# A change to a kernel

A Trainium2 kernel in raw Bass. Each change is traced through the code before it is run; then its result is given, and at the end why.

## The inputs

From the reference program:

~~~python
kernel_name = 'mk_audio_tower_d1_tok_aud1d768_r4_552327'
~~~

The reference program's inputs, by name, type and shape:

~~~text
x: float32 [4, 120000]
L0_tok_cw0: float32 [128, 1, 10]
L0_tok_cb0: float32 [128]
L0_tok_gw0: float32 [128]
L0_tok_gb0: float32 [128]
L0_tok_cw1: float32 [128, 128, 3]
L0_tok_cb1: float32 [128]
L0_tok_gw1: float32 [128]
L0_tok_gb1: float32 [128]
L0_tok_cw2: float32 [128, 128, 3]
L0_tok_cb2: float32 [128]
L0_tok_gw2: float32 [128]
L0_tok_gb2: float32 [128]
L0_tok_cw3: float32 [128, 128, 3]
L0_tok_cb3: float32 [128]
L0_tok_gw3: float32 [128]
L0_tok_gb3: float32 [128]
L0_tok_cw4: float32 [128, 128, 3]
L0_tok_cb4: float32 [128]
L0_tok_gw4: float32 [128]
L0_tok_gb4: float32 [128]
L0_tok_cw5: float32 [128, 128, 2]
L0_tok_cb5: float32 [128]
L0_tok_gw5: float32 [128]
L0_tok_gb5: float32 [128]
L0_tok_pw: float32 [192, 128]
L0_tok_pb: float32 [192]
L0_attn_W_qkv: float32 [192, 576]
L0_attn_W_proj: float32 [192, 192]
L0_attn_b_proj: float32 [192]
L0_attn_proj_mat: float32 [44, 16]
L0_ffn_w_fc: float32 [768, 192]
L0_ffn_b_fc: float32 [768]
L0_ffn_w_proj: float32 [192, 768]
L0_ffn_b_proj: float32 [192]
L0_ffn_alpha_e: float32 [3]
L0_ffn_alpha_r: float32 [3]
~~~

## The kernel

This version passes the check below. Parts that the changes do not touch are left out, as marked.

~~~python
import math
from contextlib import ExitStack
import numpy as np
import concourse.bass as bass
from concourse import mybir
ALU = mybir.AluOpType
ACT = mybir.ActivationFunctionType
AX_X = mybir.AxisListType.X
F32 = mybir.dt.float32
F16 = mybir.dt.float16
I32 = mybir.dt.int32
GELU = ACT.Gelu_apprx_tanh
B = 4
L = 120000
C = 128
P = 125
SP = L // P
K0, S0 = 10, 5
ROWS = [SP // S0 >> n for n in range(6)]
VALID = [P * r - 1 for r in ROWS]
XW = SP + S0
CH = 4
CS = CH * S0
CW = CS + S0
NCH = SP // CS
TK = 4 * CW
UR = 8
UC = UR * P
OC = UC // 2
TAPS = [K0, 3, 3, 3, 3, 2]
EPS = 1e-5
BUFR = UR + 2
PL = BUFR * P
R = ROWS[5]
E = 192
E1 = E - C
HEADS, HD, M = 12, 16, 44
FE = HEADS * M
FA = 8 * M
GR = HEADS // 2
VW = HD + 1
HID = 768
HT = HID // C
HALF = R * P // 2
NORM = 1.0 / math.sqrt(math.sqrt(HD))
RATIO = 1.0 / math.sqrt(M)
FEPS = 1e-4
EMBEDS, RATIOS = (96, 144, 192), (2, 3, 4)
SEG = ((0, 96), (96, 144), (144, 192))
class Slot:
    def __init__(self, stream, layer, batch, j, rows=UR, final=False):
        self.stream, self.layer, self.batch, self.j, self.rows, self.final = stream, layer, batch, j, rows, final
        self.par = j % 2
def plan():
    slots, loops = [], []
    def a(b, j):
        return Slot("A", 1, b, j)
    def layer_b(n, b):
        return [Slot("B", n, b, j) for j in range(ROWS[n - 1] // UR)] + [Slot("B", n, b, ROWS[n - 1] // UR, final=True)]
    def a_end(b):
        return Slot("A", 1, b, ROWS[0] // UR, final=True)
    def loop(body, times):
        first = len(slots)
        for i in range(times):
            slots.extend(body(i))
        size = (len(slots) - first) // times
        if times > 3:
            loops.append((first + size, size, times - 2))
# ... lines 69 to 87 left out
def number(slots):
# ... lines 89 to 94 left out
        u.before, u.after, u.gn, u.tail, u.tails, u.ends, u.need_halo = [], [], None, 0, [], None, 0
# ... lines 96 to 102 left out
    lead = slots[:2]
# ... lines 104 to 107 left out
        at = u.c - 2
# ... lines 109 to 120 left out
    by = {"A": [u for u in slots if u.stream == "A"], "B": [u for u in slots if u.stream == "B"]}
    for st in by.values():
        units = [u for u in st if not u.final]
        for n, u in enumerate(units):
# ... lines 125 to 133 left out
            u.nxt_g = u.nxt.g + 1 if u.nxt is not None else 0
            u.l0_wait = units[n - 2].g + 1 if u.stream == "A" and n >= 2 else 0
    issued = len(lead)
    for u in slots:
# ... lines 138 to 198 left out
def take(eng, slots, loops, work):
    s = 0
    spans = {first: (size, times) for first, size, times in loops}
    while s < len(slots):
# ... lines 203 to 209 left out
        else:
            t = slots[s]
            work(t, t.before, t.after)
            s += 1
def is_zero(n):
    return isinstance(n, int) and n == 0
def is_low(n, least):
    return isinstance(n, int) and n < least
def needs(t, p):
    return not t.final and t.layer == p.layer + 1 and t.batch == p.batch and t.head
def audio_tower(nc, x, w, par, t_in, out):
    slots, loops = plan()
    lead, n_gn = number(slots)
    outer, ctx = ExitStack(), ExitStack()
    kept = outer.enter_context(nc.sbuf_tensor("kept", [C, R * FE], F32))
    h5 = kept[:, 0:B * R * P].rearrange("c (b t) -> c b t", b=B)
    sb = lambda name, shape, dt=F32: ctx.enter_context(nc.sbuf_tensor(name, shape, dt))
    psum = lambda name, shape, dt=F32: ctx.enter_context(nc.psum_tensor(name, shape, dt))
    sem = lambda name: ctx.enter_context(nc.semaphore(name))
    y = [None] + [sb(f"y{n}", [C, (ROWS[n] + (n < 5)) * P]) for n in range(1, 6)]
    place = [0]
    def early(words):
        place[0] += words
        return y[1][:, place[0] - words:place[0]]
    wn = [early(C * TAPS[n] if n else K0 + 2) for n in range(6)]
    wn[0] = wn[0][:, 0:K0]
    wh = early(C * 3 // 2).bitcast(F16)
    wl = early(C * 3 // 2).bitcast(F16)
    w0h = sb("w0h", [C, K0], F16)
    w0l = sb("w0l", [C, K0], F16)
    w0pad = sb("w0pad", [C, CH, CW])
    w0pad16 = sb("w0pad16", [C, CH, TK], F16)
    w0T = sb("w0T", [CW, CH, C])
    w0T16 = sb("w0T16", [TK, CH, C], F16)
    wT = [None] + [sb(f"wT{n}", [C, 2, TAPS[n], C], F16) for n in range(1, 6)]
    pars = sb("pars", [C, 6, 3])
    big = sb("big", [C, 6 + B])
# ... lines 247 to 249 left out
    up = sb("up", [C, 6 + B])
    down = sb("down", [C, 6])
    unscale = sb("unscale", [C, 6 + B])
    unscale2 = sb("unscale2", [C, 6])
    ident = sb("ident", [C, C])
    ident16 = sb("ident16", [C, C], F16)
    quad = sb("quad", [C, C])
    ones = sb("ones", [C, C])
    mhalf = sb("mhalf", [C, B])
    x16 = sb("x16", [P, B, XW, 4], F16)
    xlast = sb("xlast", [C, B, S0])
    gram = sb("gram", [CW, B, CW])
    xsum = early(B * CW)[0:P, :].rearrange("p (b s) -> p b s", b=B)
    energy = early(B * CH * CW).rearrange("p (b s) -> p b s", b=B)
    acc = sb("acc", [C, 4, B])
    stat0 = sb("stat0", [C, B, 2])
    x0T = sb("x0T", [TK, 2, NCH, P], F16)
    xs = y[2][0:P, 0:B * XW].rearrange("p (b s) -> p b s", b=B)
# ... lines 268 to 273 left out
    coef0 = sb("coef0", [C, B, 2])
    coef = sb("coef", [C, 6, 2])
    p_l0 = psum("p_l0", [C, 4, 512])
    p_y = psum("p_y", [C, 2, 512])
    p_t = psum("p_t", [C, 512])
    p_m = psum("p_m", [C, 512])
    p_m16 = p_m[:, :].bitcast(F16)
    loaded_x, loaded_w, loaded_p = sem("loaded_x"), [sem(f"loaded_w{n}") for n in range(6)], sem("loaded_p")
    zeroed, halo0 = sem("zeroed"), sem("halo0")
    made_ident, made_quad, made_big = sem("made_ident"), sem("made_quad"), sem("made_big")
    all_big = sem("all_big")
    dve = sem("dve")
    w_split, w_turned, w_kept = sem("w_split"), sem("w_turned"), sem("w_kept")
    g_done, g_kept, u_done = sem("g_done"), sem("g_kept"), sem("u_done")
    x_split = sem("x_split")
    t_mm, t_kept = sem("t_mm"), sem("t_kept")
    l0_done, gelu_done, hi_done, lo_done, halo_done = sem("l0_done"), sem("gelu_done"), sem("hi_done"), sem("lo_done"), sem("halo_done")
    conv_done, evac_done = sem("conv_done"), sem("evac_done")
    gn_stat, gn_group, gn_var, gn_pow, gn_coef = sem("gn_stat"), sem("gn_group"), sem("gn_var"), sem("gn_pow"), sem("gn_coef")
    emb_done = sem("emb_done")
    block = ctx.enter_context(nc.Block())
    def buf(t, parts, ap, off=0):
        row = 1
        for d in t.shape[1:]:
            row *= d
        return bass.AP(t, off, [[row, parts]] + ap)
    def ring_rows(u, plane, row, ap):
        return buf(ring[u.stream], C, ap, off=(u.par * 2 + plane) * PL + row * P)
    def first_row(u):
        return [[P, CH], [CH * P, 2], [1, P]] if u.stream == "A" else [[1, u.rows * P]]
    def split_ap(t, u):
        return buf(t, C, [[2 * P, CH], [P, 2], [1, P]] if u.stream == "A" else [[1, u.rows * P]], off=u.slot_g * UC)
    def y_out(u):
        return y[u.layer][:, bass.ds(u.j * OC, u.size)]
    @block.sync
    def _(sp):
        sp.wait_ge(halo0, 1)
        for b in range(B):
            for p0, p1, n in ((0, 112, XW), (112, P - 1, XW), (P - 1, P, SP)):
                sp.dma_start(xs[p0:p1, b, 0:n], bass.AP(x.tensor, b * L + p0 * SP, [[SP, p1 - p0], [1, n]])).then_inc(loaded_x, 16)
        sp.dma_start(xlast[:, :, :], bass.AP(x.tensor, L - S0, [[0, C], [L, B], [1, S0]])).then_inc(loaded_x, 16)
    @block.gpsimd
    def _(pool):
        pool.memset(ident[:, :], 0.0).then_inc(zeroed, 1)
        pool.memset(ident16[:, :], 0.0).then_inc(zeroed, 1)
        pool.memset(quad[:, :], 0.25).then_inc(zeroed, 1)
        pool.memset(mhalf[:, :], -0.5).then_inc(zeroed, 1)
        for s in "AB":
            pool.memset(ring[s][:, :, :, :], 0.0).then_inc(zeroed, 1)
        pool.wait_ge(zeroed, 6)
        for m in (ident, ident16):
            pool.affine_select(out=m[:, :], in_=m[:, :], compare_op=ALU.not_equal, fill=1.0, base=0,
                               pattern=[[-1, C]], channel_multiplier=1).then_inc(made_ident, 1)
        q = quad[:, :].rearrange("p (g c) -> p g c", c=4)
        pool.affine_select(out=q, in_=q, compare_op=ALU.is_ge, fill=0.0, base=0,
                           pattern=[[-4, 32], [0, 4]], channel_multiplier=1).then_inc(made_quad, 1)
        pool.wait_ge(made_quad, 1)
        pool.affine_select(out=q, in_=q, compare_op=ALU.is_ge, fill=0.0, base=3,
                           pattern=[[4, 32], [0, 4]], channel_multiplier=-1).then_inc(made_quad, 1)
        pool.wait_ge(made_big, 1)
        pool.partition_all_reduce(bigall[:, 6:6 + B], big[:, 6:6 + B], C, bass.bass_isa.ReduceOp.max).then_inc(all_big, 1)
        def power(n, v):
            pool.wait_ge(gn_var, n)
            pool.tensor_tensor(v, v, mhalf[:, 0:v.shape[1]], ALU.pow).then_inc(gn_pow, 1)
        power(1, gs[:, 0:B])
        for t in slots:
            if t.gn is not None:
                power(t.gn + 2, gs[:, 0:1])
    @block.scalar
    def _(act):
        for n in range(6):
            act.dma_start(wn[n][:, :], w[n]).then_inc(loaded_w[n], 16)
        for n in range(6):
            for k in range(3):
                act.dma_start(pars[:, n, k:k + 1], par[n][k].rearrange("(c o) -> c o", o=1)).then_inc(loaded_p, 16)
        for n in range(6):
            act.wait_ge(w_turned, n + 1)
            if n == 0:
                nc.scalar.copy(w0T16[:, :, :], p_m16[0:TK, 0:CH * C].rearrange("p (i c) -> p i c", i=CH)).then_inc(w_kept, 1)
            else:
                nc.scalar.copy(wT[n][:, :, :, :], p_m16[:, 0:2 * TAPS[n] * C]
                         .rearrange("p (s k c) -> p s k c", s=2, k=TAPS[n])).then_inc(w_kept, 1)
        act.wait_ge(w_turned, 7)
        nc.scalar.copy(w0T[:, :, :], p_m[0:CW, 0:CH * C].rearrange("p (i c) -> p i c", i=CH)).then_inc(w_kept, 1)
        def gelu(u):
            if u.head:
                act.wait_ge(gn_coef, u.coef_need)
            if u.stream == "A":
                act.wait_ge(l0_done, u.l0 + 1)
                src = p_l0[:, 2 * u.par:2 * u.par + 2, 0:2 * CH * P // 2]
                cf = coef0[:, u.batch, :]
                dst = buf(geluf, C, [[UC // 2, 2], [1, UC // 2]], off=u.slot_g * UC)
            else:
                src = y[u.layer - 1][:, bass.ds(u.j * UC + P, u.rows * P)]
                cf = coef[:, u.layer - 1, :]
                dst = geluf[:, u.slot_g, 0:u.rows * P]
            if not is_low(u.g, 2):
                act.wait_ge(hi_done, u.g - 1)
                act.wait_ge(lo_done, u.g - 1)
            nc.scalar.activation(dst, src, GELU, bias=cf[:, 1:2], scale=cf[:, 0:1]).then_inc(gelu_done, 1)
            if not is_zero(u.buf_free):
                act.wait_ge(conv_done, u.buf_free)
            if not is_zero(u.halo_read):
                act.wait_ge(halo_done, u.halo_read)
            act.wait_ge(gelu_done, u.g + 1)
            nc.scalar.copy(ring_rows(u, 0, 2, first_row(u)), split_ap(geluf, u)).then_inc(hi_done, 1)
        def result(t):
            act.wait_ge(gn_coef, t.gn + 2)
            nc.scalar.activation(h5[:, t.batch, :], y[5][:, :], GELU, bias=coef[:, 5, 1:2], scale=coef[:, 5, 0:1]).then_inc(emb_done, 1)
        for u in lead:
            gelu(u)
        def work(t, before, after):
            for u in before:
                gelu(u)
            act.wait_ge(conv_done, t.c + 1)
            act.wait_ge(gelu_done, t.read)
            if t.layer == 5 and t.head and t.batch:
                act.wait_ge(emb_done, t.batch)
            nc.scalar.copy(y_out(t), p_y[:, t.bank, 0:t.size]).then_inc(evac_done, 1)
            if t.ends is not None:
                result(t.ends)
            for u in after:
                gelu(u)
        take(act, slots, loops, work)
    @block.vector
    def _(v):
        chain = [0]
        def link(ins):
            chain[0] += 1
            ins.then_inc(dve, 1)
            v.wait_ge(dve, chain[0])
        v.memset(xs[:, :, SP:XW], 0.0).then_inc(halo0, 1)
        v.memset(ones[:, :], 1.0).then_inc(made_ident, 1)
        v.memset(big[:, :], 0.0)
        v.memset(w0pad[:, :, :], 0.0)
        link(v.memset(w0pad16[:, :, :], 0.0))
        for n in range(6):
            v.wait_ge(loaded_w[n], 16)
            v.tensor_reduce(big[:, n:n + 1], wn[n][:, :], AX_X, ALU.max, apply_absolute_value=True)
        v.wait_ge(loaded_x, 16 * (3 * B + 1))
        link(v.tensor_reduce(big[0:P, 6:6 + B], xs, AX_X, ALU.max, apply_absolute_value=True))
        v.tensor_copy(bigall[:, 0:6], big[:, 0:6]).then_inc(made_big, 1)
        v.wait_ge(made_big, 1)
        v.wait_ge(all_big, 1)
        link(v.tensor_scalar(bigall[:, :], bigall[:, :], 1e-30, None, ALU.max))
        link(v.tensor_scalar(pow2[:, :].bitcast(I32), bigall[:, :].bitcast(I32), 0x7F800000, None, ALU.bitwise_and))
        link(v.reciprocal(inv2[:, :], pow2[:, :]))
# ... lines 421 to 427 left out
        link(v.scalar_tensor_tensor(out=w0l[:, :], in0=wn[0][:, :], scalar=up[:, 0:1], in1=w0h[:, :], op0=ALU.mult, op1=ALU.subtract))
        for part, t in ((0, w0h), (1, w0l)):
            for s in range(2):
                v.tensor_copy(buf(w0pad16, C, [[TK + 4 * S0, CH], [4, K0]], off=2 * part + s),
                              buf(t, C, [[0, CH], [1, K0]]))
        v.tensor_copy(buf(w0pad, C, [[CW + S0, CH], [1, K0]]), buf(y[1], C, [[0, CH], [1, K0]])).then_inc(w_split, 1)
        for b in range(B):
            link(v.tensor_scalar(x16[:, b, :, 0], xs[:, b, :], up[0:P, 6 + b:7 + b], None, ALU.mult))
            link(v.scalar_tensor_tensor(out=x16[:, b, :, 1], in0=xs[:, b, :], scalar=up[0:P, 6 + b:7 + b], in1=x16[:, b, :, 0],
                                        op0=ALU.mult, op1=ALU.subtract))
            v.tensor_copy(x16[:, b, :, 2:4].bitcast(I32), x16[:, b, :, 0:2].bitcast(I32)).then_inc(x_split, 1)
            v.tensor_reduce(xsum[:, b, :], buf(y[2], P, [[1, CW], [CS, NCH]], off=b * XW), AX_X, ALU.add).then_inc(x_split, 1)
        for n in range(1, 6):
            w_n = C * TAPS[n]
            if n > 1:
                v.wait_ge(w_turned, n)
            link(v.tensor_scalar(wh[:, 0:w_n], wn[n][:, :], up[:, n:n + 1], None, ALU.mult))
            v.scalar_tensor_tensor(out=wl[:, 0:w_n], in0=wn[n][:, :], scalar=up[:, n:n + 1], in1=wh[:, 0:w_n],
                                   op0=ALU.mult, op1=ALU.subtract).then_inc(w_split, 1)
        v.wait_ge(g_done, 1)
        v.tensor_copy(gram[:, :, :], p_t[0:CW, 0:B * CW].rearrange("p (b s) -> p b s", b=B)).then_inc(g_kept, 1)
        v.wait_ge(u_done, 1)
        for b in range(B):
            last = v.tensor_tensor_reduce(out=energy[:, b, :], in0=w0pad[:, :, :].rearrange("p i s -> p (i s)"), in1=p_y[:, 0, b * CH * CW:(b + 1) * CH * CW],
                                   scale=1.0, scalar=0.0, op0=ALU.mult, op1=ALU.add, accum_out=acc[:, 0, b:b + 1])
        link(last)
        v.wait_ge(u_done, 2)
        for b in range(B):
            v.tensor_tensor_reduce(out=energy[:, b, :].rearrange("p (i s) -> p i s", i=CH), in0=w0pad[:, :, :],
                                   in1=bass.AP(p_m, b * CW, [[512, C], [0, CH], [1, CW]]),
                                   scale=1.0, scalar=0.0, op0=ALU.mult, op1=ALU.add, accum_out=acc[:, 1, b:b + 1])
            last = v.tensor_tensor_reduce(out=xlast[:, b, :], in0=wn[0][:, 0:S0], in1=xlast[:, b, :],
                                          scale=1.0, scalar=0.0, op0=ALU.mult, op1=ALU.add, accum_out=acc[:, 2, b:b + 1])
        link(last)
        link(v.tensor_tensor(acc[:, 3, :], acc[:, 2, :], acc[:, 2, :], ALU.mult))
        v.tensor_tensor(acc[:, 0, :], acc[:, 0, :], acc[:, 3, :], ALU.subtract)
        link(v.tensor_tensor(acc[:, 1, :], acc[:, 1, :], acc[:, 2, :], ALU.subtract))
        v.wait_ge(loaded_p, 16 * 18)
        link(v.tensor_scalar(acc[:, 2, :], acc[:, 1, :], 1.0 / VALID[0], None, ALU.mult))
        link(v.tensor_tensor(acc[:, 3, :], acc[:, 2, :], acc[:, 2, :], ALU.mult))
        link(v.scalar_tensor_tensor(out=acc[:, 3, :], in0=acc[:, 0, :], scalar=1.0 / VALID[0], in1=acc[:, 3, :], op0=ALU.mult, op1=ALU.subtract))
        v.tensor_scalar(stat0[:, :, 0], acc[:, 2, :], pars[:, 0, 0:1], None, ALU.add)
        link(v.tensor_scalar(acc[:, 2, :], acc[:, 2, :], pars[:, 0, 0:1], None, ALU.add))
        link(v.tensor_tensor(acc[:, 2, :], acc[:, 2, :], acc[:, 2, :], ALU.mult))
        v.tensor_tensor(stat0[:, :, 1], acc[:, 2, :], acc[:, 3, :], ALU.add).then_inc(gn_stat, 1)
        def coefs(n, cnt, layer, group, out_scale, out_bias, un):
            a, t, m = gs[:, 0:cnt], gs[:, 4:4 + cnt], gs[:, 8:8 + 2 * cnt]
            mean, square = m[:, 0:2 * cnt:2], m[:, 1:2 * cnt:2]
            v.wait_ge(gn_group, n)
            link(v.tensor_copy(m, group))
            link(v.tensor_tensor(t, mean, mean, ALU.mult))
            link(v.tensor_tensor(t, square, t, ALU.subtract))
            v.tensor_scalar(a, t, 0.0, EPS, ALU.max, ALU.add).then_inc(gn_var, 1)
            v.wait_ge(gn_pow, n)
            link(v.tensor_scalar(a, a, pars[:, layer, 1:2], None, ALU.mult))
            link(v.tensor_tensor(t, mean, a, ALU.mult))
            link(v.tensor_scalar(t, t, -1.0, pars[:, layer, 2:3], ALU.mult, ALU.add))
            v.tensor_tensor(out_scale, a, un, ALU.mult)
            v.scalar_tensor_tensor(out=out_bias, in0=a, scalar=pars[:, layer, 0:1], in1=t, op0=ALU.mult, op1=ALU.add).then_inc(gn_coef, 1)
            v.wait_ge(gn_coef, n)
        coefs(1, B, 0, p_m[:, 128:128 + 2 * B], coef0[:, :, 0], coef0[:, :, 1], unscale[:, 6:6 + B])
        def keep_chunks(k, b):
            v.wait_ge(t_mm, b * NCH // 2 + k + 1)
            v.tensor_copy(buf(x0T, TK, [[1, 2 * P]], off=(b % 2) * NCH * P + k * 2 * P), p_t[0:TK, 0:2 * P]).then_inc(t_kept, 1)
        with v.Fori(0, NCH // 2) as k:
            keep_chunks(k, 0)
        def low(u):
            v.wait_ge(hi_done, u.g + 1)
            v.wait_ge(gelu_done, u.g + 1)
            nc.vector.tensor_tensor(ring_rows(u, 1, 2, first_row(u)), split_ap(geluf, u),
                                    ring_rows(u, 0, 2, first_row(u)), ALU.subtract).then_inc(lo_done, 1)
            if u.head and u.layer != 5:
                v.wait_ge(lo_done, u.g + 1)
                if u.all_before:
                    v.wait_ge(conv_done, u.all_before)
                src = ring[u.stream]
                nc.vector.tensor_copy(wrap[u.stream][:, :, :], buf(src, C, [[PL, 2], [1, P]], off=u.par * 2 * PL + 2 * P))
                nc.vector.tensor_copy(buf(src, C, [[PL, 2], [1, 2 * P]], off=(1 - u.par) * 2 * PL),
                                      buf(src, C, [[PL, 2], [1, 2 * P]], off=u.par * 2 * PL + UR * P)).then_inc(halo_done, 1)
        for u in lead:
            low(u)
        def work(t, before, after):
# ... lines 510 to 513 left out
            for m in t.tails:
# ... lines 515 to 517 left out
                nc.vector.tensor_copy(buf(src, C, [[PL, 2], [1, 2 * P]], off=m.par * 2 * PL),
                                      buf(src, C, [[PL, 2], [1, 2 * P]], off=(1 - m.par) * 2 * PL + UR * P)).then_inc(halo_done, 1)
            v.wait_ge(evac_done, t.c + 1)
            skip = P if (t.head and t.layer != 5) else 0
            size = t.size - (1 if t.last_of_layer else 0)
            stats = nc.vector.bn_stats(bst[t.stream][:, bass.ds(t.j * 6, 6)], y[t.layer][:, bass.ds(t.j * OC + skip, size - skip)])
            if t.gn is not None:
# ... lines 525 to 529 left out
                v.scalar_tensor_tensor(out=gs[:, 1:2], in0=mv[:, 1:2], scalar=unscale2[:, n:n + 1], in1=gs[:, 4:5],
                                       op0=ALU.mult, op1=ALU.add).then_inc(gn_stat, 1)
                coefs(t.gn + 2, 1, n, p_m[:, 0:2], coef[:, n, 0:1], coef[:, n, 1:2], unscale[:, n:n + 1])
            for u in after:
                low(u)
        take(v, slots, loops, work)
    @block.tensor
    def _(pe):
        pe.wait_ge(made_ident, 3)
        pe.wait_ge(w_split, 1)
        for i in range(CH):
            last = pe.transpose(p_m16[0:TK, i * C:(i + 1) * C], w0pad16[:, i, :], ident16[:, :])
        last.then_inc(w_turned, 1)
        for n in range(1, 6):
            pe.wait_ge(w_split, n + 1)
            pe.wait_ge(w_kept, n)
            for s, t in enumerate((wh, wl)):
                for k in range(TAPS[n]):
                    at = (s * TAPS[n] + k) * C
                    last = pe.transpose(p_m16[:, at:at + C], t[:, k:TAPS[n] * C:TAPS[n]], ident16[:, :])
            last.then_inc(w_turned, 1)
        pe.wait_ge(w_kept, 6)
        for i in range(CH):
            last = pe.transpose(p_m[0:CW, i * C:(i + 1) * C], w0pad[:, i, :], ident[:, :])
        last.then_inc(w_turned, 1)
        pe.wait_ge(x_split, 2 * B)
        for b in range(B):
            for c in range(NCH):
                xc = xs[:, b, c * CS:c * CS + CW]
                last = pe.matmul(p_t[0:CW, b * CW:(b + 1) * CW], xc, xc, start=(c == 0), stop=(c == NCH - 1))
        last.then_inc(g_done, 1)
        pe.wait_ge(g_kept, 1)
        pe.wait_ge(w_kept, 7)
        for b in range(B):
            for i in range(CH):
                at = (b * CH + i) * CW
                last = pe.matmul(p_y[:, 0, at:at + CW], w0T[:, i, :], gram[:, b, :], start=True, stop=True)
        last.then_inc(u_done, 1)
        pe.matmul(p_m[:, 0:B * CW], ones[0:P, :], xsum[:, :, :].rearrange("p b s -> p (b s)"), start=True, stop=True).then_inc(u_done, 1)
        pe.wait_ge(gn_stat, 1)
        pe.wait_ge(made_quad, 2)
        pe.matmul(p_m[:, 128:128 + 2 * B], quad[:, :], stat0[:, :, :].rearrange("p b s -> p (b s)"), start=True, stop=True).then_inc(gn_group, 1)
        def turn_chunks(k, b):
            n = b * NCH // 2 + k
            pe.wait_ge(t_kept, n) if not is_zero(n) else None
            for c in range(2):
                last = pe.matmul(p_t[0:TK, c * P:(c + 1) * P],
                                 buf(x16, P, [[1, TK]], off=b * 4 * XW + k * (8 * CS) + c * 4 * CS),
                                 ident16[0:P, 0:P], start=True, stop=True)
            last.then_inc(t_mm, 1)
        turn_chunks(0, 0)
        with pe.Fori(1, NCH // 2) as k:
            turn_chunks(k, 0)
        def first(u):
            pe.wait_ge(t_kept, u.batch * NCH // 2 + u.j + 1)
            if not is_zero(u.l0_wait):
                pe.wait_ge(gelu_done, u.l0_wait)
            for i in range(CH):
                last = pe.matmul(p_l0[:, 2 * u.par + i // 2, (i % 2) * 2 * P:(i % 2 + 1) * 2 * P], w0T16[:, i, :],
                                 buf(x0T, TK, [[1, 2 * P]], off=(u.batch % 2) * NCH * P + u.j * 2 * P), start=True, stop=True)
            last.then_inc(l0_done, 1)
        for u in lead:
            first(u)
        def conv(t):
            n = t.layer
            if not t.final:
                pe.wait_ge(lo_done, t.g + 1)
            if not is_zero(t.need_halo):
                pe.wait_ge(halo_done, t.need_halo)
            if not is_low(t.c, 2):
                pe.wait_ge(evac_done, t.c - 1)
            out = p_y[:, t.bank, 0:t.size]
            if t.final:
                src, q = ring[t.stream], (t.j - 1) % 2
                ops = []
                for k in range(3):
                    for wp, xp in ((0, 0), (0, 1), (1, 0)):
                        if k < 2:
                            rhs, o = buf(src, C, [[1, P]], off=(q * 2 + xp) * PL + (UR + k) * P), p_y[:, t.bank, 0:P]
                        else:
                            rhs, o = wrap[t.stream][:, xp, 1:P], p_y[:, t.bank, 0:P - 1]
                        ops.append((o, wT[n][:, wp, k, :], rhs))
            else:
                half = t.rows // 2
                base = 2 if n == 5 else 0
                ops = [(out, wT[n][:, wp, k, :], ring_rows(t, xp, base + k, [[2 * P, half], [1, P]]))
                       for k in range(TAPS[n]) for wp, xp in ((0, 0), (0, 1), (1, 0))]
            for m, (o, lhs, rhs) in enumerate(ops):
                last = pe.matmul(o, lhs, rhs, start=(m == 0), stop=(m == len(ops) - 1))
            last.then_inc(conv_done, 1)
        def group(t):
            pe.wait_ge(gn_stat, t.gn + 2)
            pe.matmul(p_m[:, 0:2], quad[:, :], gs[:, 0:2], start=True, stop=True).then_inc(gn_group, 1)
        pending = []
        def work(t, before, after):
            for u in before:
                if u.stream == "A":
                    first(u)
            if pending and needs(t, pending[0]):
                group(pending.pop())
            if t.stream == "A" and not t.final and t.batch + 1 < B:
                turn_chunks(t.j, t.batch + 1)
            conv(t)
            if pending:
                group(pending.pop())
            if t.gn is not None:
                pending.append(t)
            for u in after:
# ... lines 638 to 647 left out
    def __init__(self, sem, per, base=0):
        self.sem, self.per, self.base, self.at = sem, per, base, 0
    def wait(self, eng, b, n):
        eng.wait_ge(self.sem, b * self.per + (self.base + n))
def transformer(nc, ctx, h5, kept, w, out):
    sb = lambda name, shape, dt=F32: ctx.enter_context(nc.sbuf_tensor(name, shape, dt))
    sem = lambda name: ctx.enter_context(nc.semaphore(name))
    bank = ctx.enter_context(nc.psum_tensor("bank", [C, 8, 512], F32))
# ... lines 656 to 660 left out
    w0T = [sb("w0Ta", [C, HID]), sb("w0Tb", [E1, HID])]
# ... lines 662 to 679 left out
    ident = sb("identt", [C, C])
# ... lines 681 to 704 left out
    at = sb("at", [P, 2, E])
# ... lines 706 to 716 left out
    T = lambda name, per: Tick(sem(name), per)
# ... lines 718 to 726 left out
    KEY_BANKS, QUERY_BANKS, FORWARD_BANKS = ((2, 4), (3, 5)), ((0, 1), (4, 5)), (2, 3)
    VALUE_BANKS = (6, 7, 0)
    FEATURE_BANKS = ((4, 5), (6, 7), (0, 1))
    part = lambda what, half, *n: [(what, half, t) for t in n]
    BEFORE = part("turn", 0, 0)
    FILL = [part("hidden", 0, 0, 1), part("hidden", 0, 2, 3), part("hidden", 0, 4, 5), part("out", 0, 0, 1, 2),
            part("turn", 1, 0), part("hidden", 1, 0, 1), part("hidden", 1, 2, 3), part("hidden", 1, 4, 5),
            part("out", 1, 0, 1, 2), []]
    def tile_(t, r):
        return t[:, r * P:(r + 1) * P]
    ops = {"pw": (0, 2), "rows": (1, 3), "qkv": (2, 2), "pr": (3, 2), "fc": (4, 1), "w1": (5, 2), "bfc": (6, 1), "alpha": (7, 2), "pm": (8, 1)}
    def loaded(eng, what):
        n, times = ops[what]
        eng.wait_ge(loads[n], 16 * times)
    @block.sync
    def _(sp):
        def load(what, dst, src, slow=False):
            sp.dma_start(dst, src, allow_slow_non_contiguous=slow).then_inc(loads[ops[what][0]], 16)
        load("pw", pwn[0][:, :], w["tok_pw"][0:C, :])
        load("pw", pwn[1][:, :], w["tok_pw"][C:E, :])
        load("pm", pmn[:, :], w["attn_proj_mat"])
        for n, name in enumerate(("tok_pb", "attn_b_proj", "ffn_b_proj")):
            load("rows", rows[:, n, :], bass.AP(w[name].tensor, 0, [[0, P], [1, E]]))
        for n in range(2):
            load("qkv", wqkv[n][:, :], w["attn_W_qkv"][n * C:n * C + (C, E1)[n], :])
            load("pr", wpr[n][:, :], w["attn_W_proj"][n * C:n * C + (C, E1)[n], :])
            load("w1", w1n[n][:, :], w["ffn_w_proj"][n * C:n * C + (C, E1)[n], :])
        load("fc", fcn[:, :, :], w["ffn_w_fc"].rearrange("(t p) e -> p t e", p=C))
        load("bfc", bfc[:, :], w["ffn_b_fc"].rearrange("(t p) -> p t", p=C), slow=True)
        for n, name in enumerate(("ffn_alpha_e", "ffn_alpha_r")):
            load("alpha", alpha[:, 3 * n:3 * n + 3], bass.AP(w[name].tensor, 0, [[0, C], [1, 3]]))
        sp.sem_inc(stored.sem, 32)
        with sp.Fori(0, B) as b:
            y_k.wait(sp, b, R)
            row = b * (E * (R * P - 1))
            sp.dma_start(bass.AP(out.tensor, row, [[R * E, P - 1], [1, R * E]]), osb[0:P - 1, :, :].rearrange("p r e -> p (r e)")).then_inc(stored.sem, 16)
            sp.dma_start(bass.AP(out.tensor, row + (P - 1) * R * E, [[R * E, 1], [1, (R - 1) * E]]),
                         osb[P - 1:P, 0:R - 1, :].rearrange("p r e -> p (r e)")).then_inc(stored.sem, 16)
        sp.wait_ge(stored.sem, 32 * B + 32)
    @block.gpsimd
    def _(pool):
        def step(ins, n):
            ins.then_inc(made, 1)
            pool.wait_ge(made, n)
        pool.memset(ident[:, :], 0.0).then_inc(made, 1)
        pool.memset(spread[:, :, :], 0.0).then_inc(made, 1)
        pool.memset(own[:, :], 1.0).then_inc(made, 1)
        step(pool.memset(kvmask[:, :, :], 1.0), 4)
        pool.iota(hnum_i[:, :], pattern=[[C, HT]], base=0, channel_multiplier=1).then_inc(made, 1)
        pool.affine_select(out=ident[:, :], in_=ident[:, :], compare_op=ALU.not_equal, fill=1.0, base=0,
                           pattern=[[-1, C]], channel_multiplier=1).then_inc(made, 1)
        pool.affine_select(out=spread[:, :, :], in_=spread[:, :, :], compare_op=ALU.not_equal, fill=1.0, base=0,
                           pattern=[[0, 8], [-1, HD]], channel_multiplier=1).then_inc(made, 1)
        pool.affine_select(out=own[:, :], in_=own[:, :], compare_op=ALU.is_ge, fill=0.0, base=0,
                           pattern=[[-HD, 8]], channel_multiplier=1).then_inc(made, 1)
        m = kvmask[:, :, :].rearrange("p g (a v) -> p g a v", a=2)
        step(pool.affine_select(out=m, in_=m, compare_op=ALU.is_ge, fill=0.0, base=0,
                                pattern=[[0, GR], [-M, 2], [0, VW]], channel_multiplier=1), 9)
        pool.affine_select(out=own[:, :], in_=own[:, :], compare_op=ALU.is_ge, fill=0.0, base=HD - 1,
                           pattern=[[HD, 8]], channel_multiplier=-1).then_inc(made, 1)
        pool.affine_select(out=m, in_=m, compare_op=ALU.is_ge, fill=0.0, base=M - 1,
                           pattern=[[0, GR], [M, 2], [0, VW]], channel_multiplier=-1).then_inc(made, 1)
        pool.memset(mhalf[:, :], -0.5).then_inc(made, 1)
        pool.memset(vals[:, :, :], 1.0).then_inc(made, 1)
        pool.memset(kmax[:, :, :], -3e38).then_inc(made, 1)
        pool.memset(feps[:, :], FEPS * RATIO).then_inc(made, 1)
        with pool.Fori(0, B) as b:
            var_t.wait(pool, b, 1)
            pool.tensor_tensor(rs[:, :], rs[:, :], mhalf[:, :], ALU.pow).then_inc(pow_t.sem, 1)
        pool.wait_ge(gmax, 1)
        pool.partition_all_reduce(kmin[:, 1:2], kmin[:, 0:1], C, bass.bass_isa.ReduceOp.max).then_inc(gmax_all, 1)
        with pool.Fori(0, B) as b:
            var2.wait(pool, b, 1)
            pool.tensor_tensor(rs[:, :], rs[:, :], mhalf[:, :], ALU.pow).then_inc(pow2.sem, 1)
    @block.scalar
    def _(act):
        S = nc.scalar
        def turned(b, mm, kept, half, banks):
            mm.wait(act, b, half + 1)
            for n, rowsn in enumerate((C, E1)):
                S.copy(xc[n][:, half * HALF:(half + 1) * HALF], bank[0:rowsn, banks[n], 0:HALF]).then_inc(kept.sem, 1)
        def project(b, mm, kept, banks):
            for half in range(2):
                for n, rowsn in enumerate((C, E1)):
                    mm.wait(act, b, 2 * half + n + 1)
                    src = bank[0:rowsn, banks[half][n], 0:HALF]
                    S.copy(ft[n][:, half * HALF:(half + 1) * HALF], src).then_inc(kept.sem, 1)
                    S.activation(sq[n][:, half * HALF:(half + 1) * HALF], src, ACT.Square).then_inc(kept.sem, 1)
        act.wait_ge(ready, 1)
# ... lines 816 to 820 left out
        def attend(b, first, f):
# ... lines 822 to 825 left out
            for s in range(R + 4):
# ... lines 827 to 839 left out
                if 0 <= s - 3 < R:
                    r = s - 3
                    at_mm.wait(act, b, r + 1)
                    if r >= 2 or not first:
                        pr_mm.wait(act, b, r - 1)
                    S.copy(atT[0][:, r % 2, :], bank[0:C, 6, 0:P]).then_inc(at_k.sem, 1)
                    S.copy(atT[1][:, r % 2, :], bank[0:E1, 6, 128:128 + P]).then_inc(at_k.sem, 1)
                forward(f, FILL[s])
        def forward(f, work):
# ... lines 849 to 866 left out
    def _(v):
        chain = [0]
        body = [None, 0, 0]
        def link(ins):
            ins.then_inc(ch, 1)
            if body[0] is None:
                chain[0] += 1
                v.wait_ge(ch, chain[0])
            else:
                body[1] += 1
                v.wait_ge(ch, body[0] * body[2] + (chain[0] + body[1]))
# ... lines 878 to 916 left out
        v.tensor_copy(w0T[1][:, 0:512], bank[0:E1, 5, :])
        v.tensor_copy(w0T[1][:, 512:768], bank[0:E1, 6, 0:256]).then_inc(twk, 1)
        v.wait_ge(tw, 4)
        for p in range(3):
# ... lines 921 to 939 left out
        def wide(k, n0, n):
            return bass.AP(k[0], k[1] + n0, [[2 * HEADS, P], [1, n], [0, M]])
        def embed(b):
            for q in range(R // 2):
                h_mm.wait(v, b, q + 1)
                last = v.tensor_tensor(res[:, b, 2 * q:2 * q + 2, :], bank[0:P, 1 + q, 0:2 * E].rearrange("p (r e) -> p r e", r=2),
                                       bass.AP(rows, 0, [[3 * E, P], [0, 2], [1, E]]), ALU.add)
            link(last)
            normed(b, lambda r: res[:, b, r, :], var_t, pow_t, xn_t)
# ... lines 949 to 975 left out
        def looped(times, links, work):
            with v.Fori(0, times) as i:
                body[0], body[1], body[2] = i, 0, links
                work(i)
            assert body[1] == links, body[1]
            chain[0] += links * times
            body[0] = None
# ... lines 983 to 1029 left out
        def forward(f, work):
            if f is None:
                return
            for what, half, r in work:
                if what == "out":
                    if half == 0 and r == 0:
                        v.wait_ge(stored.sem, f * 32 + 32)
                    r += 3 * half
                    y_mm.wait(v, f, r + 1)
                    link(v.tensor_tensor(osb[:, r, :], bank[0:P, FORWARD_BANKS[r % 3 % 2], 0:E], rows[:, 2, :], ALU.add))
                    v.tensor_tensor(osb[:, r, :], osb[:, r, :], res[:, f, r, :], ALU.add).then_inc(y_k.sem, 1)
# ... lines 1041 to 1070 left out
        def mm(out, pairs, inc=None):
            for n, (lhs, rhs) in enumerate(pairs):
                last = pe.matmul(out, lhs, rhs, start=(n == 0), stop=(n == len(pairs) - 1))
            if inc:
                last.then_inc(inc.sem, 1)
        def turn(b, need, done, half, banks):
            for k in range(3):
                r = 3 * half + k
                need.wait(pe, b, r + 1)
                pe.transpose(bank[0:C, banks[0], k * P:(k + 1) * P], xn[:, r, 0:C], ident[0:P, 0:P])
                last = pe.transpose(bank[0:E1, banks[1], k * P:(k + 1) * P], xn[:, r, C:E], ident[0:P, 0:P])
            last.then_inc(done.sem, 1)
        def project(src, col, done, banks):
            for half in range(2):
                for n, rn in enumerate((C, E1)):
                    c0 = col + n * C
                    mm(bank[:, banks[half][n], 0:HALF],
                       [(wqkv[k][:, c0:c0 + C], src(k, half)) for k in range(2)], done)
        def features(r, a, c, done):
            mm(bank[0:P, a, 0:FA], [(tile_(ft[0], r), feat[0][:, :, :].rearrange("p h m -> p (h m)"))])
            mm(bank[0:P, a, FA:FA + HEADS], [(tile_(sq[n], r), diag[n][:, :]) for n in range(2)])
            mm(bank[0:P, c, 0:FE - FA], [(tile_(ft[1], r), feat[1][:, :, :].rearrange("p h m -> p (h m)"))], done)
        def embed(b):
            hc.wait(pe, b, 1)
            for q in range(R // 2):
                mm(bank[0:P, 1 + q, 0:E], [(tile_(hcur, 2 * q), pwT[:, :])])
                mm(bank[0:P, 1 + q, E:2 * E], [(tile_(hcur, 2 * q + 1), pwT[:, :])], h_mm)
# ... lines 1098 to 1208 left out
_CONV = [f"L0_tok_{k}{n}" for n in range(6) for k in ("cw", "cb", "gw", "gb")]
_REST = ["tok_pw", "tok_pb", "attn_W_qkv", "attn_W_proj", "attn_b_proj", "attn_proj_mat", "ffn_w_fc", "ffn_b_fc",
         "ffn_w_proj", "ffn_b_proj", "ffn_alpha_e", "ffn_alpha_r"]
def kernel(**inputs):
# ... lines 1213 to 1218 left out
    for name in ["x"] + _CONV + ["L0_" + n for n in _REST]:
# ... lines 1220 to 1223 left out
        args[name] = nc.dram_tensor(f"in_{name}", a.shape, _mybir.dt.from_np(a.dtype), kind="ExternalInput").ap()
    out = nc.dram_tensor("out", (B, R * P - 1, E), _mybir.dt.float32, kind="ExternalOutput").ap()
# ... lines 1226 to 1231 left out
~~~

## The check

Each version is built for the chip and then run in the instruction-level simulator with its race detector on. The run must end, and the outputs must be finite and agree with the reference within bounds. A version can fail by a data race, a semaphore race, a deadlock, NaN or inf, wrong values, a read of memory that it has not written, or a refusal by the build. The simulator fills memory that was never written with NaN and refuses most reads of bytes that still belong to an earlier tile.

## Change 1, to the kernel above

~~~diff
--- before.py
+++ after.py
@@ -233,8 +233,8 @@
         return y[1][:, place[0] - words:place[0]]
     wn = [early(C * TAPS[n] if n else K0 + 2) for n in range(6)]
     wn[0] = wn[0][:, 0:K0]
-    wh = early(C * 3 // 2).bitcast(F16)
-    wl = early(C * 3 // 2).bitcast(F16)
+    wh = [early(C * 3 // 2).bitcast(F16) for _ in range(2)]
+    wl = [early(C * 3 // 2).bitcast(F16) for _ in range(2)]
     w0h = sb("w0h", [C, K0], F16)
     w0l = sb("w0l", [C, K0], F16)
     w0pad = sb("w0pad", [C, CH, CW])
@@ -277,15 +277,15 @@
     p_y = psum("p_y", [C, 2, 512])
     p_t = psum("p_t", [C, 512])
     p_m = psum("p_m", [C, 512])
-    p_m16 = p_m[:, :].bitcast(F16)
-    loaded_x, loaded_w, loaded_p = sem("loaded_x"), [sem(f"loaded_w{n}") for n in range(6)], sem("loaded_p")
+    p_w16 = [p_m[:, :].bitcast(F16), p_l0[:, 3, :].bitcast(F16)]
+    loaded_x, loaded_w, loaded_p, loaded_xl = [sem(f"loaded_x{n}") for n in range(2)], [sem(f"loaded_w{n}") for n in range(6)], sem("loaded_p"), sem("loaded_xl")
     zeroed, halo0 = sem("zeroed"), sem("halo0")
     made_ident, made_quad, made_big = sem("made_ident"), sem("made_quad"), sem("made_big")
     all_big = sem("all_big")
     dve = sem("dve")
     w_split, w_turned, w_kept = sem("w_split"), sem("w_turned"), sem("w_kept")
     g_done, g_kept, u_done = sem("g_done"), sem("g_kept"), sem("u_done")
-    x_split = sem("x_split")
+    x_split, x_summed = sem("x_split"), sem("x_summed")
     t_mm, t_kept = sem("t_mm"), sem("t_kept")
     l0_done, gelu_done, hi_done, lo_done, halo_done = sem("l0_done"), sem("gelu_done"), sem("hi_done"), sem("lo_done"), sem("halo_done")
     conv_done, evac_done = sem("conv_done"), sem("evac_done")
@@ -308,10 +308,10 @@
     @block.sync
     def _(sp):
         sp.wait_ge(halo0, 1)
-        for b in range(B):
+        for b in range(0, B, 2):
             for p0, p1, n in ((0, 112, XW), (112, P - 1, XW), (P - 1, P, SP)):
-                sp.dma_start(xs[p0:p1, b, 0:n], bass.AP(x.tensor, b * L + p0 * SP, [[SP, p1 - p0], [1, n]])).then_inc(loaded_x, 16)
-        sp.dma_start(xlast[:, :, :], bass.AP(x.tensor, L - S0, [[0, C], [L, B], [1, S0]])).then_inc(loaded_x, 16)
+                sp.dma_start(xs[p0:p1, b:b + 2, 0:n], bass.AP(x.tensor, b * L + p0 * SP, [[SP, p1 - p0], [L, 2], [1, n]])).then_inc(loaded_x[b // 2], 16)
+        sp.dma_start(xlast[:, :, :], bass.AP(x.tensor, L - S0, [[0, C], [L, B], [1, S0]])).then_inc(loaded_xl, 16)
     @block.gpsimd
     def _(pool):
         pool.memset(ident[:, :], 0.0).then_inc(zeroed, 1)
@@ -346,15 +346,18 @@
         for n in range(6):
             for k in range(3):
                 act.dma_start(pars[:, n, k:k + 1], par[n][k].rearrange("(c o) -> c o", o=1)).then_inc(loaded_p, 16)
-        for n in range(6):
-            act.wait_ge(w_turned, n + 1)
-            if n == 0:
-                nc.scalar.copy(w0T16[:, :, :], p_m16[0:TK, 0:CH * C].rearrange("p (i c) -> p i c", i=CH)).then_inc(w_kept, 1)
-            else:
-                nc.scalar.copy(wT[n][:, :, :, :], p_m16[:, 0:2 * TAPS[n] * C]
-                         .rearrange("p (s k c) -> p s k c", s=2, k=TAPS[n])).then_inc(w_kept, 1)
-        act.wait_ge(w_turned, 7)
-        nc.scalar.copy(w0T[:, :, :], p_m[0:CW, 0:CH * C].rearrange("p (i c) -> p i c", i=CH)).then_inc(w_kept, 1)
+        act.wait_ge(w_turned, 1)
+        nc.scalar.copy(w0T16[:, :, :], p_w16[0][0:TK, 0:CH * C].rearrange("p (i c) -> p i c", i=CH)).then_inc(w_kept, 1)
+        act.wait_ge(w_turned, 2)
+        nc.scalar.copy(w0T[:, :, :], p_l0[0:CW, 2, 0:CH * C].rearrange("p (i c) -> p i c", i=CH)).then_inc(w_kept, 1)
+        with act.Fori(0, NCH // 4) as k:
+            for half in range(2):
+                act.wait_ge(t_mm, k * 2 + (half + 1))
+                nc.scalar.copy(buf(x0T, TK, [[1, 2 * P]], off=k * 4 * P + half * 2 * P), p_l0[0:TK, half, 0:2 * P]).then_inc(t_kept, 1)
+        for n in range(1, 6):
+            act.wait_ge(w_turned, n + 2)
+            nc.scalar.copy(wT[n][:, :, :, :], p_w16[(n + 1) % 2][:, 0:2 * TAPS[n] * C]
+                     .rearrange("p (s k c) -> p s k c", s=2, k=TAPS[n])).then_inc(w_kept, 1)
         def gelu(u):
             if u.head:
                 act.wait_ge(gn_coef, u.coef_need)
@@ -410,8 +413,10 @@
         for n in range(6):
             v.wait_ge(loaded_w[n], 16)
             v.tensor_reduce(big[:, n:n + 1], wn[n][:, :], AX_X, ALU.max, apply_absolute_value=True)
-        v.wait_ge(loaded_x, 16 * (3 * B + 1))
-        link(v.tensor_reduce(big[0:P, 6:6 + B], xs, AX_X, ALU.max, apply_absolute_value=True))
+        v.wait_ge(loaded_x[0], 16 * 3)
+        v.tensor_reduce(big[0:P, 6:8], xs[:, 0:2, :], AX_X, ALU.max, apply_absolute_value=True)
+        v.wait_ge(loaded_x[1], 16 * 3)
+        link(v.tensor_reduce(big[0:P, 8:6 + B], xs[:, 2:B, :], AX_X, ALU.max, apply_absolute_value=True))
         v.tensor_copy(bigall[:, 0:6], big[:, 0:6]).then_inc(made_big, 1)
         v.wait_ge(made_big, 1)
         v.wait_ge(all_big, 1)
@@ -431,30 +436,37 @@
                 v.tensor_copy(buf(w0pad16, C, [[TK + 4 * S0, CH], [4, K0]], off=2 * part + s),
                               buf(t, C, [[0, CH], [1, K0]]))
         v.tensor_copy(buf(w0pad, C, [[CW + S0, CH], [1, K0]]), buf(y[1], C, [[0, CH], [1, K0]])).then_inc(w_split, 1)
-        for b in range(B):
+        def split_x(b):
             link(v.tensor_scalar(x16[:, b, :, 0], xs[:, b, :], up[0:P, 6 + b:7 + b], None, ALU.mult))
             link(v.scalar_tensor_tensor(out=x16[:, b, :, 1], in0=xs[:, b, :], scalar=up[0:P, 6 + b:7 + b], in1=x16[:, b, :, 0],
                                         op0=ALU.mult, op1=ALU.subtract))
             v.tensor_copy(x16[:, b, :, 2:4].bitcast(I32), x16[:, b, :, 0:2].bitcast(I32)).then_inc(x_split, 1)
-            v.tensor_reduce(xsum[:, b, :], buf(y[2], P, [[1, CW], [CS, NCH]], off=b * XW), AX_X, ALU.add).then_inc(x_split, 1)
-        for n in range(1, 6):
+        def split_w(n):
             w_n = C * TAPS[n]
-            if n > 1:
+            h, l = wh[n % 2], wl[n % 2]
+            if n > 2:
                 v.wait_ge(w_turned, n)
-            link(v.tensor_scalar(wh[:, 0:w_n], wn[n][:, :], up[:, n:n + 1], None, ALU.mult))
-            v.scalar_tensor_tensor(out=wl[:, 0:w_n], in0=wn[n][:, :], scalar=up[:, n:n + 1], in1=wh[:, 0:w_n],
+            link(v.tensor_scalar(h[:, 0:w_n], wn[n][:, :], up[:, n:n + 1], None, ALU.mult))
+            v.scalar_tensor_tensor(out=l[:, 0:w_n], in0=wn[n][:, :], scalar=up[:, n:n + 1], in1=h[:, 0:w_n],
                                    op0=ALU.mult, op1=ALU.subtract).then_inc(w_split, 1)
+        split_x(0)
+        for b in range(B):
+            v.tensor_reduce(xsum[:, b, :], buf(y[2], P, [[1, CW], [CS, NCH]], off=b * XW), AX_X, ALU.add).then_inc(x_summed, 1)
         v.wait_ge(g_done, 1)
         v.tensor_copy(gram[:, :, :], p_t[0:CW, 0:B * CW].rearrange("p (b s) -> p b s", b=B)).then_inc(g_kept, 1)
+        split_w(1)
+        split_w(2)
+        split_x(1)
         v.wait_ge(u_done, 1)
         for b in range(B):
             last = v.tensor_tensor_reduce(out=energy[:, b, :], in0=w0pad[:, :, :].rearrange("p i s -> p (i s)"), in1=p_y[:, 0, b * CH * CW:(b + 1) * CH * CW],
                                    scale=1.0, scalar=0.0, op0=ALU.mult, op1=ALU.add, accum_out=acc[:, 0, b:b + 1])
         link(last)
         v.wait_ge(u_done, 2)
+        v.wait_ge(loaded_xl, 16)
         for b in range(B):
             v.tensor_tensor_reduce(out=energy[:, b, :].rearrange("p (i s) -> p i s", i=CH), in0=w0pad[:, :, :],
-                                   in1=bass.AP(p_m, b * CW, [[512, C], [0, CH], [1, CW]]),
+                                   in1=bass.AP(p_y, 512 + b * CW, [[1024, C], [0, CH], [1, CW]]),
                                    scale=1.0, scalar=0.0, op0=ALU.mult, op1=ALU.add, accum_out=acc[:, 1, b:b + 1])
             last = v.tensor_tensor_reduce(out=xlast[:, b, :], in0=wn[0][:, 0:S0], in1=xlast[:, b, :],
                                           scale=1.0, scalar=0.0, op0=ALU.mult, op1=ALU.add, accum_out=acc[:, 2, b:b + 1])
@@ -485,12 +497,14 @@
             v.tensor_tensor(out_scale, a, un, ALU.mult)
             v.scalar_tensor_tensor(out=out_bias, in0=a, scalar=pars[:, layer, 0:1], in1=t, op0=ALU.mult, op1=ALU.add).then_inc(gn_coef, 1)
             v.wait_ge(gn_coef, n)
-        coefs(1, B, 0, p_m[:, 128:128 + 2 * B], coef0[:, :, 0], coef0[:, :, 1], unscale[:, 6:6 + B])
+        for n in range(3, 6):
+            split_w(n)
+            if n - 1 < B:
+                split_x(n - 1)
+        coefs(1, B, 0, p_y[:, 1, 0:2 * B], coef0[:, :, 0], coef0[:, :, 1], unscale[:, 6:6 + B])
         def keep_chunks(k, b):
             v.wait_ge(t_mm, b * NCH // 2 + k + 1)
             v.tensor_copy(buf(x0T, TK, [[1, 2 * P]], off=(b % 2) * NCH * P + k * 2 * P), p_t[0:TK, 0:2 * P]).then_inc(t_kept, 1)
-        with v.Fori(0, NCH // 2) as k:
-            keep_chunks(k, 0)
         def low(u):
             v.wait_ge(hi_done, u.g + 1)
             v.wait_ge(gelu_done, u.g + 1)
@@ -536,52 +550,60 @@
     @block.tensor
     def _(pe):
         pe.wait_ge(made_ident, 3)
-        pe.wait_ge(w_split, 1)
-        for i in range(CH):
-            last = pe.transpose(p_m16[0:TK, i * C:(i + 1) * C], w0pad16[:, i, :], ident16[:, :])
-        last.then_inc(w_turned, 1)
-        for n in range(1, 6):
-            pe.wait_ge(w_split, n + 1)
-            pe.wait_ge(w_kept, n)
-            for s, t in enumerate((wh, wl)):
-                for k in range(TAPS[n]):
-                    at = (s * TAPS[n] + k) * C
-                    last = pe.transpose(p_m16[:, at:at + C], t[:, k:TAPS[n] * C:TAPS[n]], ident16[:, :])
-            last.then_inc(w_turned, 1)
-        pe.wait_ge(w_kept, 6)
-        for i in range(CH):
-            last = pe.transpose(p_m[0:CW, i * C:(i + 1) * C], w0pad[:, i, :], ident[:, :])
-        last.then_inc(w_turned, 1)
-        pe.wait_ge(x_split, 2 * B)
         for b in range(B):
+            pe.wait_ge(loaded_x[b // 2], 16 * 3)
             for c in range(NCH):
                 xc = xs[:, b, c * CS:c * CS + CW]
                 last = pe.matmul(p_t[0:CW, b * CW:(b + 1) * CW], xc, xc, start=(c == 0), stop=(c == NCH - 1))
         last.then_inc(g_done, 1)
+        pe.wait_ge(w_split, 1)
+        for i in range(CH):
+            last = pe.transpose(p_w16[0][0:TK, i * C:(i + 1) * C], w0pad16[:, i, :], ident16[:, :])
+        last.then_inc(w_turned, 1)
+        for i in range(CH):
+            last = pe.transpose(p_l0[0:CW, 2, i * C:(i + 1) * C], w0pad[:, i, :], ident[:, :])
+        last.then_inc(w_turned, 1)
+        def turn_chunks(k, b, into):
+            for c in range(2):
+                last = pe.matmul(into[0:TK, c * P:(c + 1) * P],
+                                 buf(x16, P, [[1, TK]], off=b * 4 * XW + k * (8 * CS) + c * 4 * CS),
+                                 ident16[0:P, 0:P], start=True, stop=True)
+            last.then_inc(t_mm, 1)
+        pe.wait_ge(x_split, 1)
+        turn_chunks(0, 0, p_l0[:, 0, :])
+        turn_chunks(1, 0, p_l0[:, 1, :])
+        with pe.Fori(1, NCH // 4) as k:
+            for half in range(2):
+                pe.wait_ge(t_kept, k * 2 + (half - 1))
+                turn_chunks(k * 2 + half, 0, p_l0[:, half, :])
         pe.wait_ge(g_kept, 1)
-        pe.wait_ge(w_kept, 7)
+        pe.wait_ge(w_kept, 2)
         for b in range(B):
             for i in range(CH):
                 at = (b * CH + i) * CW
                 last = pe.matmul(p_y[:, 0, at:at + CW], w0T[:, i, :], gram[:, b, :], start=True, stop=True)
         last.then_inc(u_done, 1)
-        pe.matmul(p_m[:, 0:B * CW], ones[0:P, :], xsum[:, :, :].rearrange("p b s -> p (b s)"), start=True, stop=True).then_inc(u_done, 1)
+        pe.wait_ge(x_summed, B)
+        pe.matmul(p_y[:, 1, 0:B * CW], ones[0:P, :], xsum[:, :, :].rearrange("p b s -> p (b s)"), start=True, stop=True).then_inc(u_done, 1)
+        def turn_weights(n):
+            pe.wait_ge(w_split, n + 1)
+            pe.wait_ge(w_kept, n)
+            for s, t in enumerate((wh[n % 2], wl[n % 2])):
+                for k in range(TAPS[n]):
+                    at = (s * TAPS[n] + k) * C
+                    last = pe.transpose(p_w16[(n + 1) % 2][:, at:at + C], t[:, k:TAPS[n] * C:TAPS[n]], ident16[:, :])
+            last.then_inc(w_turned, 1)
+        turn_weights(1)
+        turn_weights(2)
         pe.wait_ge(gn_stat, 1)
         pe.wait_ge(made_quad, 2)
-        pe.matmul(p_m[:, 128:128 + 2 * B], quad[:, :], stat0[:, :, :].rearrange("p b s -> p (b s)"), start=True, stop=True).then_inc(gn_group, 1)
-        def turn_chunks(k, b):
-            n = b * NCH // 2 + k
-            pe.wait_ge(t_kept, n) if not is_zero(n) else None
-            for c in range(2):
-                last = pe.matmul(p_t[0:TK, c * P:(c + 1) * P],
-                                 buf(x16, P, [[1, TK]], off=b * 4 * XW + k * (8 * CS) + c * 4 * CS),
-                                 ident16[0:P, 0:P], start=True, stop=True)
-            last.then_inc(t_mm, 1)
-        turn_chunks(0, 0)
-        with pe.Fori(1, NCH // 2) as k:
-            turn_chunks(k, 0)
+        pe.matmul(p_y[:, 1, 0:2 * B], quad[:, :], stat0[:, :, :].rearrange("p b s -> p (b s)"), start=True, stop=True).then_inc(gn_group, 1)
+        for n in range(3, 6):
+            turn_weights(n)
+        pe.wait_ge(w_kept, 7)
+        pe.wait_ge(x_split, B)
         def first(u):
-            pe.wait_ge(t_kept, u.batch * NCH // 2 + u.j + 1)
+            pe.wait_ge(t_kept, NCH // 2 if u in lead else u.batch * NCH // 2 + u.j + 1)
             if not is_zero(u.l0_wait):
                 pe.wait_ge(gelu_done, u.l0_wait)
             for i in range(CH):
@@ -628,7 +650,8 @@
             if pending and needs(t, pending[0]):
                 group(pending.pop())
             if t.stream == "A" and not t.final and t.batch + 1 < B:
-                turn_chunks(t.j, t.batch + 1)
+                pe.wait_ge(t_kept, (t.batch + 1) * (NCH // 2) + t.j)
+                turn_chunks(t.j, t.batch + 1, p_t)
             conv(t)
             if pending:
                 group(pending.pop())
~~~

### Trace

1. Hunks in order.
 - `wh`, `wl` become lists of two `early` pieces in y[1].
 - `p_m16` becomes `p_w16` = [p_m, p_l0 bank 3]. `loaded_x` becomes two semaphores. `loaded_xl` and `x_summed` are new.
 - sync: one DMA carries two batches, and xlast signals `loaded_xl`.
 - scalar: keeps w0T16 from p_m and w0T from p_l0 bank 2, then 24 x0T chunks from p_l0 banks 0 and 1, then wT1..5.
 - vector: two max reduces, `split_x`, `split_w`, xsum on `x_summed`, later splits placed after the stats, p_y bank 1 for sums and groups, and no batch-0 `keep_chunks` loop.
 - tensor: gram first, then w0 transposes, chunks, u products, sums and weights; changed waits in `first` and `work`.

2. Space in y[1]: it holds 97*125 = 12125 words. Early use is 12 + 4*384 + 256 + 4*192 + 100 + 400 = 3072, so it fits. Each half-piece gives 384 f16, and `w_n` is at most 128*3 = 384. `wn[0]` is still the first piece, so `buf(y[1], C, [[0, CH], [1, K0]])` still reads it.

3. Loads: destination `xs[p0:p1, b:b + 2, 0:n]` is [parts, 2, n], and the source is `[[SP, p1 - p0], [L, 2], [1, n]]`. The highest read of a 965-long row is 123*960 + 965 = 119045, inside a batch of 120000. Each `loaded_x[i]` gets three DMAs, so 48 is the full count. The Trainium skill's DMA page says that only the full increments show that all data landed, and 48 is that. Does PE see the zeroed halo of partition 124 without waiting on `halo0`? The memset increments `halo0`, sync waits for it before its DMAs, and PE waits for those DMAs, so the chain covers it. xlast is read after `v.wait_ge(loaded_xl, 16)`.

4. Maxima: `big[0:P, 6:8]` and `big[0:P, 8:10]` cover four batches. The first reduce has no semaphore, so is the pool read of it ordered? The skill's DRAIN section warns about a same-engine read right behind a write with no wait; here a second long reduce is linked and waited before the `made_big` increment, and ScalarE/VectorE queues are strict FIFO. The pool waits `made_big`.

5. PE start. Gram uses only xs: b = 0, 1 after `loaded_x[0]`, b = 2, 3 after `loaded_x[1]`. Groups in p_t run one after another, each with start at c = 0 and 48 chunks, so no group is open when the next clears the bits. Then `w_split` 1, four transposes to p_m (512 f16), and four fp32 transposes to p_l0 bank 2 (512 words, exactly a bank). `w_turned` reaches 1, then 2, and scalar waits for 1 and 2 with matching sources.

6. Chunks. `x_split` 1 is set at the end of `split_x(0)`, ahead of vector's `g_done` wait, so no cycle forms. PE writes chunk 0 to bank 0 and chunk 1 to bank 1.
 - Loop k=1: chunk 2 waits `t_kept` 1, chunk 3 waits 2. k=6: chunks 12 and 13 wait 11 and 12. k=11: chunks 22 and 23 wait 21 and 22.
 - Scalar at (k, half) waits `t_mm` 2k+half+1 and writes offset k*500 + half*250 = (2k+half)*250, where `first` reads `u.j * 2 * P`. The last is chunk 23, and `t_kept` ends at 24.
 - Each wait covers the previous user of the same bank. PE writing one bank while scalar reads the other touches distinct banks.

7. Is `t_kept` now a semaphore raised by two engines with no order? Scalar gives 1..24 and vector gives 25 on. Vector's batch-1 `keep_chunks` needs `t_mm` 25, issued by PE only after lead `first` waited `NCH // 2` = 24 and after `pe.wait_ge(t_kept, (t.batch + 1) * (NCH // 2) + t.j)`, which is 24 at j=0. Every scalar increment therefore precedes every vector one. For j=23 of batch 0 the wait is 47, as the removed `n` gave. Lines 510 to 513, which presumably call `keep_chunks`, are left out and unchanged.

8. u products: `w_kept` 2 means w0T is kept. Gram is kept under `g_kept`. PE writes p_y bank 0, 400 columns. Sums wait `x_summed` 4 and go to p_y bank 1, 100 columns; vector may then be reading bank 0, which is another bank. Vector reads bank 1 after `u_done` 2 through `bass.AP(p_y, 512 + b * CW, [[1024, C], ...])`; the row is 2*512 = 1024, so the address is bank 1. The group matmul into bank 1 follows `gn_stat` 1, set after those reads, and `coefs` reads columns 0:8 after `gn_group` 1.

9. Could conv overwrite p_y bank 1 before `coefs` has copied it? The first convs have no evac wait, but they wait `lo_done`. `low` runs on vector after `coefs`, which links that copy. This closes.

10. Weights by hand. `w_split`: n+1 for weight n. `w_turned`: n+2. `w_kept`: n+2.
 - turn 1 → p_m, needs `w_kept` 1 (w0T16 out of p_m). turn 2 → bank 3, previously unused. turn 3 → p_m, needs 3 = wT1 kept. turn 4 → bank 3, needs 4 = wT2 kept. turn 5 → p_m, needs 5 = wT3 kept.
 - `split_w(3)` rewrites `wh[1]` after `w_turned` 3 = weight 1 turned; `split_w(4)` after 4 = weight 2; `split_w(5)` after 5 = weight 3.
 - Scalar's source `p_w16[(n + 1) % 2]` matches PE's index.

11. Progress through the middle: vector emits `split_w(1)`, `split_w(2)` and `split_x(1)` after `g_kept`, then waits `u_done`. PE reaches `u_done` needing only chunks, `g_kept`, `w_kept` 2 and `x_summed`. PE then turns weights 1 and 2, waits `gn_stat`, issues the group and turns 3..5. Vector meets `split_w(3..5)` before `coefs`; `split_w(5)` needs turn 3, which needs `w_split` 4 from `split_w(3)`, already passed, and wT1 kept by scalar, whose chunk loop is over. No cycle.

12. `split_x(n - 1)` runs for n = 3, 4, giving batches 2 and 3; `x_split` ends at 4 and `pe.wait_ge(x_split, B)` is met. Batch 1 is used first in `work`, after that wait.

13. Before `first` writes p_l0: banks 0 and 1 are free at `t_kept` 24, bank 2 at `w_kept` 2, bank 3 after wT4, covered by `pe.wait_ge(w_kept, 7)`. p_m is free for later groups by the same wait, since wT5 is the seventh. p_t was read out under `g_kept`.

14. Reuse of y[1] and y[2] by evacuation: scalar waits `conv_done`; that conv follows PE's transposes, gram and sums matmul in its queue, and through `lo_done` every vector access to xs, wn and xsum. The bounds hold.

15. Operands: the transposes write f16 into a bitcast bank in whole even runs, and PE fp32 outputs stay inside one bank. Scalar writes f16 into SBUF x0T. `k * 2 + (half - 1)` is a register expression of the kind that `t.c - 1` already uses. `into` is either the tensor p_t or a slice of p_l0, both sliced on two dims.

16. Weighing: no broken count, order or bank was found. The riskiest new access is the pair of p_l0 banks reused by chunks and then by `first`, closed by `pe.wait_ge(t_kept, NCH // 2 if u in lead else ...)` with `w_kept` 7. The remaining doubt is stale names in unprinted lines and the two-engine `t_kept`. A pass is forecast.

Verdict before the run: it passes the check (chance of passing: 87 in 100).

### Result

The version passed the check.

## Why change 1 passed

A near version failed with a semaphore race:

~~~text
SemaphoreRace: DVE (I-2085) waits for semaphore $100 loaded_x >= 48, which can be met by SP (I-53) (incremented it to 16), SP (I-54) (incremented it to 32), SP (I-55) (incremented it to 48) and also by SP (I-56) (incremented it to 64), SP (I-57) (incremented it to 80), SP (I-58) (incremented it to 96): on hardware the wait may pass after either.
~~~

From that version to this one:

~~~diff
--- before.py
+++ after.py
@@ -279,5 +279,5 @@
     p_m = psum("p_m", [C, 512])
     p_w16 = [p_m[:, :].bitcast(F16), p_l0[:, 3, :].bitcast(F16)]
-    loaded_x, loaded_w, loaded_p, loaded_xl = sem("loaded_x"), [sem(f"loaded_w{n}") for n in range(6)], sem("loaded_p"), sem("loaded_xl")
+    loaded_x, loaded_w, loaded_p, loaded_xl = [sem(f"loaded_x{n}") for n in range(2)], [sem(f"loaded_w{n}") for n in range(6)], sem("loaded_p"), sem("loaded_xl")
     zeroed, halo0 = sem("zeroed"), sem("halo0")
     made_ident, made_quad, made_big = sem("made_ident"), sem("made_quad"), sem("made_big")
@@ -311,5 +311,5 @@
         for b in range(0, B, 2):
             for p0, p1, n in ((0, 112, XW), (112, P - 1, XW), (P - 1, P, SP)):
-                sp.dma_start(xs[p0:p1, b:b + 2, 0:n], bass.AP(x.tensor, b * L + p0 * SP, [[SP, p1 - p0], [L, 2], [1, n]])).then_inc(loaded_x, 16)
+                sp.dma_start(xs[p0:p1, b:b + 2, 0:n], bass.AP(x.tensor, b * L + p0 * SP, [[SP, p1 - p0], [L, 2], [1, n]])).then_inc(loaded_x[b // 2], 16)
         sp.dma_start(xlast[:, :, :], bass.AP(x.tensor, L - S0, [[0, C], [L, B], [1, S0]])).then_inc(loaded_xl, 16)
     @block.gpsimd
@@ -414,7 +414,7 @@
             v.wait_ge(loaded_w[n], 16)
             v.tensor_reduce(big[:, n:n + 1], wn[n][:, :], AX_X, ALU.max, apply_absolute_value=True)
-        v.wait_ge(loaded_x, 16 * 3)
+        v.wait_ge(loaded_x[0], 16 * 3)
         v.tensor_reduce(big[0:P, 6:8], xs[:, 0:2, :], AX_X, ALU.max, apply_absolute_value=True)
-        v.wait_ge(loaded_x, 16 * 6)
+        v.wait_ge(loaded_x[1], 16 * 3)
         link(v.tensor_reduce(big[0:P, 8:6 + B], xs[:, 2:B, :], AX_X, ALU.max, apply_absolute_value=True))
         v.tensor_copy(bigall[:, 0:6], big[:, 0:6]).then_inc(made_big, 1)
@@ -551,6 +551,6 @@
     def _(pe):
         pe.wait_ge(made_ident, 3)
-        pe.wait_ge(loaded_x, 16 * 6)
         for b in range(B):
+            pe.wait_ge(loaded_x[b // 2], 16 * 3)
             for c in range(NCH):
                 xc = xs[:, b, c * CS:c * CS + CW]
~~~

The easiest place to break was the split load. The old kernel waited once, for all 13 DMAs on `loaded_x`; a wait for everything is met by only one set of increments. The change wants the first half early, which on one semaphore would be a wait for a partial count. It is avoided by `.then_inc(loaded_x[b // 2], 16)`: each semaphore has exactly three DMAs, so `v.wait_ge(loaded_x[0], 16 * 3)` is a wait for the full count 48, as is the one on `loaded_x[1]`.

The near version put all six x DMAs on one `loaded_x`. Its message says that `>= 48` can be met by I-53 to I-55 but also by I-56 to I-58: the vector could reduce `xs[:, 0:2, :]` before that half had landed. Its waits for `16 * 6` were totals, and the message names only the 48. The rule comes from the message and from the Trainium skill's DMA page, which says that a shared semaphore can be filled by a later DMA's early completions, and asks for one semaphore per slot in flight. Three may share one here because nothing waits for fewer than all three.

Of the other new orders, `w_kept` 7 before `first` writes `p_l0` closes in the printed lines; `t_kept` 24 before vector's first increment closes through the `t_mm` wait in `keep_chunks`, if the left-out lines call it only for batches after the first.

On a chip. No chip run of this version is shown, and a pass in the simulator leaves that open.

The trace in hindsight. Step 3 decided it: three DMAs per `loaded_x[i]`, 48 as the full count, with the skill's page on full increments. It did not ask what one shared semaphore would do, but its reason covers that case.

The early words recount to 3072 of 12125, the chunk waits to 1 and 2, 11 and 12, 21 and 22, and the wait at j=23 to 47.

The pass settles, for the simulator, the doubt of step 7 about `t_kept` being raised by two engines, and that of step 16 about stale names in unprinted lines. Step 7 rested on the left-out vector `work` lines for the call of `keep_chunks`.

To carry over. When a load is split so that a consumer starts on the first part, check that every wait is for the full count of the DMAs on its semaphore, or that each increment it does not count is ordered after the wait or after the increments it counts; failing that, a wait for part of the count needs a semaphore of its own.
